# A change to a kernel

A Trainium2 kernel in raw Bass. Each change is traced through the code before it is run; then its result is given, and at the end why.

## The inputs

From the reference program:

~~~python
kernel_name = 'mk_decoder_preln_d1_seqx_r4_24f6f0'
~~~

The reference program's inputs, by name, type and shape:

~~~text
x: float32 [2, 1024, 256]
ctx_1024: float32 [2, 77, 256]
L0_attn_qkv_w: float32 [256, 768]
L0_attn_qkv_b: float32 [768]
L0_attn_out_w: float32 [256, 256]
L0_attn_out_b: float32 [256]
L0_attn_g_attn: float32 [256]
L0_attn_b_attn: float32 [256]
L0_attn_g1: float32 [256]
L0_attn_b1: float32 [256]
L0_attn_g2: float32 [256]
L0_attn_b2: float32 [256]
L0_attn_w_ctx: float32 [256, 256]
L0_attn_w_x: float32 [256, 256]
L0_attn_b_inl: float32 [256]
L0_attn_ff_w1: float32 [256, 1024]
L0_attn_ff_b1: float32 [1024]
L0_attn_ff_w2: float32 [1024, 256]
L0_attn_ff_b2: float32 [256]
L0_xattn_Wq: float32 [256, 256]
L0_xattn_bq: float32 [256]
L0_xattn_Wk: float32 [256, 256]
L0_xattn_bk: float32 [256]
L0_xattn_Wv: float32 [256, 256]
L0_xattn_bv: float32 [256]
L0_xattn_Wo: float32 [256, 256]
L0_xattn_bo: float32 [256]
L0_ffn_W_in: float32 [2040, 256]
L0_ffn_b_in: float32 [2040]
L0_ffn_W_out: float32 [256, 2040]
~~~

## The kernel

This version passes the check below. Parts that the changes do not touch are left out, as marked.

~~~python
from contextlib import ExitStack
import concourse.bass as bass
from concourse import mybir
F32 = mybir.dt.float32
F32R = mybir.dt.float32r
BF16 = mybir.dt.bfloat16
ALU = mybir.AluOpType
ACT = mybir.ActivationFunctionType
AX_X = mybir.AxisListType.X
P = 128
BATCH, SEQ, D = 2, 1024, 256
TOK = BATCH * SEQ
KT = D // P
CH = 512
NCH = TOK // CH
# ... lines 16 to 21 left out
NITER, DT = 8, 0.1
WPIECE = (KT * FF + FT * D) // NITER
TREES, DEPTH = 8, 7
# ... lines 25 to 27 left out
WT = 2 * P * KT + 2 * D
# ... lines 29 to 44 left out
def layer(nc, a, out_t):
    r3 = nc.dram_tensor("r3", (ITS, HT, SEQ), F32).ap()
    xr3 = nc.dram_tensor("xr3", (BATCH * KT, HT, SEQ), F32).ap()
    ctx = ExitStack()
    with ctx:
        def sb(name, shape, dt=F32, stack=ctx):
            return stack.enter_context(nc.sbuf_tensor(name, shape, dt))
        def with_low(name, shape, stack=ctx):
# ... lines 53 to 58 stand in the diff
        pflat = psum[:].rearrange("p b n -> p (b n)")
        def bank(i, n=CH):
            return psum[:, i, 0:n]
        def tok(t, k, c):
            return t[:, k, bass.ds(c * CH, CH)]
        vec = sb("vec", [P, NVEC])
        mean_w = sb("mean_w", [P, P])
        ident = sb("ident", [P, P])
        ident_b = sb("ident_b", [P, P], BF16)
        caus_f = sb("caus_f", [P, P])
        causal_b = sb("causal_b", [P, P], BF16)
        vbias = sb("vbias", [P, D])
        same_head = caus_f
        b1_scaled = sb("b1_scaled", [P, KT])
# ... lines 73 to 78 stand in the diff
        wide = sb("wide", [P, KT, TOK])
        part_max = sb("part_max", [P, 32, SEQ // P])
        row_max = sb("row_max", [P, 32])
        neg_max = sb("neg_max", [32, 2, P], F32R)
        xrow_max = sb("xrow_max", [P, 2, 32])
        rs1 = xrow_max[:, 0, 0:NCH * 2 * TPC].rearrange("p (c w t) -> p c w t", c=NCH, w=2)
        s_w3 = ExitStack()
        w3 = sb("w3", [P, KT, 3 * D], F32, s_w3)
# ... lines 87 to 92 left out
        s_self = ExitStack()
# ... lines 94 to 100 left out
        k1 = sb("k1", [P, 2, 4, SEQ], F32R, s_self)
        k2 = sb("k2", [P, 2, 2, 2, SEQ], F32R, s_self)
        vq = sb("vq", [P, 2, SEQ // P, 4, 32], F32, s_self)
        s_self.close()
        s_w3.close()
        s_decide = ExitStack()
        decide = sb("decide", [P, 2, CH], BF16, s_decide)
        s_decide.close()
# ... lines 109 to 114 stand in the diff
        xrecip = sb("xrecip", [P, BATCH * KT, SEQ // HD])
        wt_bias = sb("wt_bias", [P, TREES, 2])
        s_tree = ExitStack()
        silu = sb("silu", [P, 2, 2, CH], F32, s_tree)
        masked, masked_lo = with_low("masked", [P, 2, 2, CH], s_tree)
        masked_hi = sb("masked_hi", [P, 2, 2, CH], F32, s_tree)
        s_tree.close()
        s_xq2 = ExitStack()
        xq2 = sb("xq2", [P, 3, 2, SEQ], F32R, s_xq2)
        s_xq2.close()
# ... lines 125 to 128 left out
        xvbias = early[:, 1, 0:D]
        sel_f = early[:, 1, D:2 * D]
        wx01 = early[:, 1, 2 * D:4 * D].rearrange("p (k n) -> p k n", k=KT)
        s_scan = ExitStack()
        attn_o = sb("attn_o", [P, KT, TOK], F32, s_scan)
        s_scan.close()
        nrm_hi = sb("nrm_hi", [P, NCH, KT, CH])
        def tree_weights(name, stack):
            raw, low = with_low(name, [P, 2, WT], stack)
            high = sb(f"{name}_hi", [P, 2, WT], F32, stack)
            return [(raw[:, i], low[:, i], high[:, i]) for i in range(2)]
        s_late = ExitStack()
        xq_b = [None] * BATCH
        xq_b[0] = sb("xq_b0", [P, 2, KT, SEQ], F32, s_late)
# ... lines 143 to 148 stand in the diff
        act_u = sb("act_u", [P, KT, TOK], F32, s_scan)
        s_scan.close()
        s_late = ExitStack()
        xprob = sb("xprob", [P, 2, 2, 2, CH], F32, s_late)
        xq_b[1] = sb("xq_b1", [P, 2, KT, SEQ], F32, s_late)
        quot_b = [sb(f"quot_b{b}", [P, 2, KT, SEQ], F32, s_late) for b in range(BATCH)]
        s_late.close()
        late_w = [tree_weights(f"wt{i}", s_late) for i in (3, 1, 2)]
        tree_w += late_w[1] + late_w[2] + late_w[0]
        s_late.close()
        hid, hid_lo = with_low("hid", [P, FT, CH])
# ... lines 160 to 166 stand in the diff
        c_in, w_in3, w_out3, w_late, x0_in, out_st = [
            sem(n) for n in ("c_in", "w_in3", "w_out3", "w_late", "x0_in", "out_st")]
        zeros_set, ones_set, blank_set = sem("zeros_set"), sem("ones_set"), sem("blank_set")
        wt_bias_in = sem("wt_bias_in")
        consts, wx01_ready = sem("consts"), sem("wx01_ready")
        class Norm:
            total, mean, d_ready, sq, sqs, var, sd, rs, bc = [
                sem(f"ln_{s}") for s in ("total", "mean", "d_ready", "sq", "sqs", "var", "sd", "rs", "bc")]
            def __init__(self, at, src, ready, per, d, bank, signals, gain=None, plus=0,
# ... lines 176 to 178 left out
                self.at = at * NCH
                self.out, self.scaled, self.hi = [sem(f"ln{at + 1}_{n}") if n in signals else None
# ... lines 181 to 185 left out
        res1, res2, res4, res5 = sem("res1"), sem("res2"), sem("res4"), sem("res5")
        ln1 = Norm(0, nrm, None, 0, res, lambda c: (0, 1, 4, 4)[c], ("out", "scaled"),
                   scratch=prob[:].rearrange("p a b c n -> p (a b c n)").rearrange("p (k t) -> p k t", k=KT))
        ln2 = Norm(1, res, res1, 1, nrm, lambda c: 5 + c % 2, ("scaled",), "g1",
                   scratch=x0)
        ln3 = Norm(2, res, res2, 2, nrm, lambda c: (0, 5, 6, 7)[c], ("out", "scaled", "hi"), "g2")
        ln4 = Norm(3, res, res4, 2, nrm, lambda c: 6 + c % 2, ("out",), plus=2)
        ln5 = Norm(4, res, res5, 2, nrm, lambda c: (7, 5, 3, 3)[c], ("out", "scaled", "hi"),
                   late=lambda c: (7, 3, 3, 3)[c])
        xl_bc, xl_scaled, b1_set, mean_in, vec_in = [
            sem(n) for n in ("xl_bc", "xl_scaled", "b1_set", "mean_in", "vec_in")]
        qk_ps, qk_hi, qk_raw, qk_lo, v_ps, v_done, keys_one = [
            sem(n) for n in ("qk_ps", "qk_hi", "qk_raw", "qk_lo", "v_ps", "v_done", "keys_one")]
        mx_ps, mx_free, mx_row, mx_turned, mx_neg = [
            sem(n) for n in ("mx_ps", "mx_free", "mx_row", "mx_turned", "mx_neg")]
        st_ps, prob_ready, prob_masked, vq_ready, pv_ps, o_done = [
            sem(n) for n in ("st_ps", "prob_ready", "prob_masked", "vq_ready", "pv_ps", "o_done")]
        k1_first = sem("k1_first")
        k1_in, q2k2_in, neg_in, sum_in = [[sem(f"{n}{i}") for i in range(2)] for n in ("k1_in", "q2k2_in", "neg_in", "sum_in")]
        num_in = [[sem(f"num_in{b}{i}") for i in range(2)] for b in range(BATCH)]
# ... lines 206 to 211 stand in the diff
        xmx_ps, xmx_free, xst_ps, xprob_ready, xpv_ps, xo_done = [
            sem(n) for n in ("xmx_ps", "xmx_free", "xst_ps", "xprob_ready", "xpv_ps", "xo_done")]
        xq2_in = [sem(f"xq2_in{i}") for i in range(3)]
        xnum_in, xsum_in = [[sem(f"{n}{i}") for i in range(2)] for n in ("xnum_in", "xsum_in")]
        xrec, xrec_st, xden_in = sem("xrec"), sem("xrec_st"), sem("xden_in")
        part_set, xspread, xden_ps = sem("part_set"), sem("xspread"), sem("xden_ps")
        attn_ready, op_ps, ctx_ready = sem("attn_ready"), sem("op_ps"), sem("ctx_ready")
        y_ready, z_ps, u_ready, lag_ready, c_ps, c_ready, z_set = [
            sem(n) for n in ("y_ready", "z_ps", "u_ready", "lag_ready", "c_ps", "c_ready", "z_set")]
        wff_in, wff_h, wff_l, ff1_ps, gelu, hid_h, hid_l, ff2_ps, x0_added = [sem(n) for n in (
            "wff_in", "wff_h", "wff_l", "ff1_ps", "gelu", "hid_h", "hid_l", "ff2_ps", "x0_added")]
        xattn_ready, xo_ps = sem("xattn_ready"), sem("xo_ps")
        lg_ps, silu_ready, dec_ready, cnt_ps, msk_ready, msk_h, msk_l, out_ps, tree_out, wt_h, wt_l = [
            sem(n) for n in ("lg_ps", "silu_ready", "dec_ready", "cnt_ps", "msk_ready", "msk_h", "msk_l", "out_ps",
                             "tree_out", "wt_h", "wt_l")]
        wt_in = [sem(f"wt_in{i}") for i in range(2)]
# ... lines 228 to 275 left out
        def cols_of(c):
            return slice(c * CH, (c + 1) * CH)
        def rounded(t):
            return t.bitcast(F32R)
        def three(pe, out, w_hi, w_lo, x_hi, x_lo, start, stop):
            pe.matmul(out, rounded(w_hi), rounded(x_hi), start=start, stop=False)
            pe.matmul(out, rounded(w_hi), rounded(x_lo), start=False, stop=False)
            return pe.matmul(out, rounded(w_lo), rounded(x_hi), start=False, stop=stop)
# ... lines 284 to 293 left out
        STEPS = TREES * NCH
        by_batch = [range(b * NCH // BATCH, (b + 1) * NCH // BATCH) for b in range(BATCH)]
# ... lines 296 to 299 left out
        UNITS = 2 * NCH
        SCAN = [(0, 0), (0, 1)] + [at for n in range(1, NITER) for at in ((n, 0), (n - 1, 2), (n, 1), (n - 1, 3))] \
            + [(NITER - 1, 2), (NITER - 1, 3)]
        AGAIN = [(n, c) for n, c in SCAN if n < NITER - 1]
        def done_at(n, u):
            return 2 * SCAN.index((n, u // 2)) + u % 2 + 1
        def again_at(n, u):
            return 2 * AGAIN.index((n, u // 2)) + u % 2 + 1
        def unit_at(u):
            return slice((u // 2) * CH, (u // 2 + 1) * CH)
        def state(n):
            return (nrm, act_u)[n % 2]
# ... lines 312 to 317 left out
        def pieces_in(n):
            return range(2 * n - 2, 2 * n) if 1 <= n <= NITER // 2 else range(0)
        def norm_beside(c):
            return (ln3, 2) if c == 0 else (ln4, c - 1)
        def context_bank(m):
            return psum[:, 4, m * D:m * D + BATCH * CTXP]
        def cross(n):
            return n // 4, n // 2 % 2, n % 2
        def xq_part(c, m, part):
            return xq_b[c // 2][:, part, m, c % 2 * CH:(c % 2 + 1) * CH]
# ... lines 328 to 341 left out
        def part(j):
# ... lines 343 to 360 left out
        def _(sp):
            for c in range(NCH):
                sp.dma_start(nrm[:, :, c * CH:(c + 1) * CH], a["xT"][:, :, c * CH:(c + 1) * CH]).then_inc(x_in[c], 16)
# ... lines 364 to 390 left out
            def pack_self(n):
# ... lines 392 to 394 left out
                for h in range(4):
                    sp.dma_start(nrm[64 * qd + HD * h:64 * qd + HD * h + HD, m, b * SEQ:(b + 1) * SEQ],
# ... lines 397 to 431 left out
                if n >= 2 and n % 2 == 0:
                    spread_self(n // 2 - 1)
                if n + 1 < XQUADS:
                    load_neg_max(n + 1)
            pack_self(XQUADS - 1)
            spread_self(ITS - 1)
            sp.wait_ge(attn_ready, NCH)
# ... lines 439 to 447 stand in the diff
                    rows = slice(32 * pair, 32 * pair + 32)
                    sp.dma_start(xk_raw[32 * r:32 * r + 32, :, pair, :], (xk_lo if r == 1 else xk_hi)[rows])\
                        .then_inc(xk_in, 16)
            def load_q(n, at):
                b, m, qd = cross(n)
                for r in range(3):
                    for p in range(2):
# ... lines 455 to 478 left out
            for n in range(XQUADS):
                if n + 1 < XQUADS:
                    load_neg(n + 1)
                if n + 2 < XQUADS:
                    b, m, qd = cross(n + 2)
                    sp.wait_ge(xq_free, 2 * (2 * b + 1) + m + 1)
                    if n == 0:
                        sp.wait_ge(ff1_ps, FT * NCH)
# ... lines 487 to 507 left out
            for c in range(NCH - 1):
                sp.wait_ge(tree_out, c + 2)
                sp.dma_start(out_t[:, :, c * CH:(c + 1) * CH], res[:, :, c * CH:(c + 1) * CH]).then_inc(out_st, 16)
            for m in range(KT):
                sp.wait_ge(tree_out, NCH + m + 1)
                sp.dma_start(out_t[:, m, cols_of(NCH - 1)], res[:, m, cols_of(NCH - 1)]).then_inc(out_st, 16)
            sp.wait_ge(out_st, 16 * (NCH + 1))
        @block.gpsimd
        def _(pool):
# ... lines 517 to 530 left out
            def qk_low(c, t):
                pool.wait_ge(qk_raw, qk_at(c, t) + 1)
                at = slice(c % 2 * CH, (c % 2 + 1) * CH)
                pool.tensor_tensor(nat_lo[:, t, at].bitcast(F32R), nat_lo[:, t, at], nat_hi[:, t, at], ALU.subtract)\
                    .then_inc(qk_lo, 1)
            def copy_values(n):
# ... lines 537 to 540 left out
                pool.tensor_tensor(vq[:, qd, :, :, 0:HD],
                                   values[:, 2 * b + m, :, 64 * qd:64 * qd + 64].rearrange("p t (h d) -> p t h d", h=4),
                                   vbias[:, at].rearrange("p (o h d) -> p o h d", o=1, h=4)
                                   .to_broadcast([P, SEQ // P, 4, HD]), ALU.add).then_inc(vq_ready, 1)
# ... lines 545 to 555 left out
                            pool.affine_select(out=blk, in_=blk, compare_op=ALU.is_ge, fill=0.0, base=0,
                                               pattern=[[0, 2], [1, P]], channel_multiplier=-1)\
                                .then_inc(prob_masked, 1)
                    if s == 4 and n + 1 < XQUADS:
                        pool.wait_ge(v_done, 4 * place(n + 1)[0] + 4)
                        copy_values(n + 1)
                    if qk_tile_of(n, s):
                        qk_low(*qk_tile_of(n, s))
# ... lines 564 to 570 stand in the diff
            pool.wait_ge(w_late, 16 * 4)
            pool.tensor_copy(sel[:], sel_f).then_inc(xkeys, 1)
            def split_weights(i):
                pool.wait_ge(wt_in[i % 2], 16 * (i // 2) + 16)
                pool.tensor_copy(rounded(hi_of(i)), raw_of(i)).then_inc(wt_h, 1)
                pool.wait_ge(wt_h, i + 1)
                pool.tensor_tensor(rounded(lo_of(i)), raw_of(i), hi_of(i), ALU.subtract).then_inc(wt_l, 1)
            pool.wait_ge(x0_in, 16)
            for c in range(NCH):
                pool.wait_ge(ln3.d_ready, 2 * (ln3.at + c) + 2)
                for m in range(KT):
                    pool.tensor_tensor(res[:, m, cols_of(c)], res[:, m, cols_of(c)], x0[:, m, cols_of(c)], ALU.add)\
                        .then_inc(x0_added, 1)
            pool.wait_ge(xk_hi_s, KT)
            pool.wait_ge(c_ps, UNITS)
            for h in range(P // HD):
                ins = pool.tensor_scalar(kbd[:, h, :].rearrange("p (k n) -> p k n", k=KT), xk_hi, v_("hmask", h),
                                         None, ALU.mult)
# ... lines 589 to 591 left out
            for j in range(2):
                ins = pool.tensor_scalar(xk2[0:XROWS + 2, j].rearrange("p m s n -> p (m s) n"),
                                         xk_raw[0:XROWS + 2].rearrange("p m s n -> p (m s) n"),
                                         v_("jmask", j, XROWS + 2), None, ALU.mult)
# ... lines 596 to 605 left out
            def widen(i):
                pool.wait_ge(part_set, 1)
                pool.wait_ge(xrec, i + 1)
                pool.tensor_tensor(quot_b[0][:, 1, i, :].rearrange("p (s n) -> p s n", s=HD),
                                   xrecip[:, i, :].rearrange("p (o n) -> p o n", o=1).to_broadcast([P, HD, SEQ // HD]),
                                   own_part[:].rearrange("p (s o) -> p s o", o=1).to_broadcast([P, HD, SEQ // HD]),
                                   ALU.mult).then_inc(xspread, 1)
# ... lines 613 to 623 left out
        def _(act):
# ... lines 625 to 630 left out
            def square(L):
                def chunk(c):
# ... lines 633 to 635 left out
                    act.activation(L.square(c), L.d[:, :, cols_of(c)], ACT.Square).then_inc(L.sq, 1)
                return chunk
            def deviation(L):
                def chunk(c):
                    act.wait_ge(L.var, L.at + c + 1)
# ... lines 641 to 645 left out
            def both_deviations(c):
                act.wait_ge(ln1.var, c + 1)
# ... lines 648 to 651 left out
            def first_bias(c):
                for k in range(KT):
                    act.wait_ge(ln1.scaled, 2 * c + k + 1)
                    act.activation(nrm[:, k, cols_of(c)], nrm[:, k, cols_of(c)], ACT.Identity, bias=v_("b_attn", k))\
# ... lines 656 to 666 left out
            def keep_values(u):
                b, tt = u // 4, 2 * (u % 4)
                act.wait_ge(v_ps, u + 1)
                act.activation(values[:, 2 * b:2 * b + 2, tt:tt + 2, :],
                               bank(2 + u % 2).rearrange("p (t k f) -> p k t f", t=2, k=KT), ACT.Copy).then_inc(v_done, 1)
# ... lines 672 to 698 left out
            def read_out(n, c):
# ... lines 700 to 705 left out
                act.activation(stage[:, qd, c * CH:(c + 1) * CH], bank(4), ACT.Copy).then_inc(o_done, 1)
            for n in range(XQUADS):
# ... lines 708 to 719 left out
                if n == 4:
                    act.wait_ge(qk_ps, len(QK_TILES))
                    for i, w in enumerate(("wo", "wctx", "wx")):
                        act.dma_start(w3[:, :, i * D:(i + 1) * D], a[w]).then_inc(w_out3, 16)
            read_out(XQUADS - 1, 1)
            def attention_out(c):
                for m in range(KT):
                    act.wait_ge(op_ps, 2 * c + m + 1)
                    act.activation(attn_o[:, m, cols_of(c)], bank(out_bank(c, m)), ACT.Identity, bias=v_("bo", m))\
                        .then_inc(ctx_ready, 1)
            def first_state(c):
                for k in range(KT):
                    act.wait_ge(b1_set, 1)
                    act.wait_ge(ln2.scaled, 2 * c + k + 1)
                    act.activation(nrm[:, k, cols_of(c)], nrm[:, k, cols_of(c)], ACT.Identity,
                                   bias=b1_scaled[:, k:k + 1], scale=1 / (DT * DT)).then_inc(begun, 1)
            def context_term(c):
                act.wait_ge(c_ps, 2 * c + 2)
                act.wait_ge(res1, c + 1)
                for m in range(KT):
                    act.activation(attn_o[:, m, cols_of(c)], bank(2 * c + m), ACT.Identity, bias=v_("binl", m))\
                        .then_inc(c_ready, 1)
            def drive(n, u):
                act.wait_ge(z_ps, done_at(n, u // 2 * 2 + 1))
                if n > 0:
                    act.wait_ge(lag_ready, again_at(n - 1, u))
                if n == 0:
                    act.activation(state(n + 1)[:, u % 2, unit_at(u)], bank(u), ACT.Tanh, bias=v_("binl", u % 2))\
                        .then_inc(u_ready, 1)
                else:
                    act.activation(state(n + 1)[:, u % 2, unit_at(u)], bank(u), ACT.Tanh).then_inc(u_ready, 1)
            def set_context(n, u):
                act.wait_ge(u_ready, done_at(n, u))
                act.activation(bank(u), attn_o[:, u % 2, unit_at(u)], ACT.Copy).then_inc(z_set, 1)
            def drive_chunk(n, c):
                for u in (2 * c, 2 * c + 1):
                    drive(n, u)
# ... lines 757 to 762 stand in the diff
            deviation(ln2)(0)
            square(ln2)(1)
            context_term(0)
            attention_out(2)
            first_state(0)
            deviation(ln2)(1)
            context_term(1)
            square(ln2)(2)
            attention_out(3)
            first_state(1)
            deviation(ln2)(2)
            square(ln2)(3)
# ... lines 775 to 787 stand in the diff
                    context_term(3)
                if (n, c) == (1, NCH - 1):
                    act.wait_ge(wff_in, 16)
                if c == NCH - 1:
                    for i in pieces_in(n):
                        act.activation(rounded(wff_hi[:, piece(i)]), wff[:, piece(i)], ACT.Copy).then_inc(wff_h, 1)
                if (n, c) == (NITER - 1, 1):
                    square(ln3)(0)
                if (n, c) == (NITER - 1, 2):
                    deviation(ln3)(0)
            def third_high(c):
                for k in range(KT):
                    act.wait_ge(ln3.scaled, 2 * c + k + 1)
                    act.activation(rounded(nrm_hi[:, c, k, :]), nrm[:, k, cols_of(c)], ACT.Identity,
# ... lines 802 to 811 left out
            def xq_high(c, m):
                act.wait_ge(xq_ps, 2 * c + m + 1)
                act.wait_ge(x0_added, 2 * NCH)
                act.activation(rounded(xq_part(c, m, 0)), bank(xq_bank(c)), ACT.Identity, bias=v_("xbq", m))\
# ... lines 816 to 818 left out
            for c in range(NCH):
                norm, nc = norm_beside(c)
                for m in range(FT + 1):
                    if m < FT:
# ... lines 823 to 825 left out
                        act.activation(hid[:, m, :], bank(ff1_bank(m)), ACT.Gelu, bias=v_("ffb1", m)).then_inc(gelu, 1)
# ... lines 827 to 830 left out
                    for i in hidden_after(c, m):
                        act.wait_ge(gelu, FT * c + i + 5)
                        act.activation(rounded(hid_hi[:, i, :]), hid[:, i, :], ACT.Copy).then_inc(hid_h, 1)
# ... lines 834 to 859 left out
            def cross_out(g):
# ... lines 861 to 866 left out
                act.activation(stage[:, n % 2, g % 2 * CH:(g % 2 + 1) * CH], bank(4), ACT.Copy).then_inc(xo_done, 1)
# ... lines 868 to 872 left out
            def tree_high(c):
                if c >= 2:
                    act.wait_ge(lg_ps, TREES * (c - 1))
                for k in range(KT):
                    act.wait_ge(ln5.out, 2 * c + k + 1)
                    act.activation(rounded(tree_hi[:, c % 2, k]), nrm[:, k, cols_of(c)], ACT.Copy).then_inc(ln5.hi, 1)
# ... lines 879 to 899 left out
            act.wait_ge(wt_bias_in, 16)
            def activate(st):
# ... lines 902 to 905 left out
                for half in range(2):
                    act.activation(silu[:, st.buf, half, :], bank(logit_bank(st.g, half)), ACT.Silu,
                                   bias=wt_bias[:, st.tree, half:half + 1]).then_inc(silu_ready, 1)
            def high_part(st):
# ... lines 910 to 912 left out
                act.activation(rounded(masked_hi[:, st.buf]), masked[:, st.buf], ACT.Copy).then_inc(msk_h, 1)
# ... lines 914 to 922 left out
        def _(dve):
            def total(L):
                def chunk(c):
                    dve.wait_ge(*((x_in[c], 16) if L.ready is None else (L.ready, L.per * (c + 1) + L.plus)))
                    if L.at + c >= 2:
                        dve.wait_ge(L.mean, L.at + c - 1)
                    dve.tensor_tensor(L.sum_of(0, c), L.src[:, 0, cols_of(c)], L.src[:, 1, cols_of(c)], ALU.add)\
                        .then_inc(L.total, 1)
                return chunk
            def center(L):
                def chunk(c):
                    dve.wait_ge(L.mean, L.at + c + 1)
                    for k in range(KT):
                        dve.tensor_tensor(L.d[:, k, cols_of(c)], L.src[:, k, cols_of(c)], bank(L.bank(c)), ALU.subtract)\
                            .then_inc(L.d_ready, 1)
                return chunk
            def total_squares(L):
                def chunk(c):
                    dve.wait_ge(L.sq, L.at + c + 1)
                    if L.at + c >= 2:
                        dve.wait_ge(L.var, L.at + c - 1)
                    dve.tensor_tensor(L.sum_of(1, c), L.square(c)[:, 0], L.square(c)[:, 1], ALU.add).then_inc(L.sqs, 1)
# ... lines 945 to 952 left out
            def scale(L):
                def chunk(c):
                    dve.wait_ge(L.bc, L.at + c + 1)
                    for k in range(KT):
                        at, r = nrm[:, k, cols_of(c)], bank(L.late(c))
                        if L.gain:
                            dve.scalar_tensor_tensor(at, at, v_(L.gain, k), r, ALU.mult, ALU.mult).then_inc(L.scaled, 1)
                        else:
                            dve.tensor_tensor(at, at, r, ALU.mult).then_inc(L.out, 1)
# ... lines 962 to 965 left out
            def scale_twice(c):
                dve.wait_ge(ln1.bc, c + 1)
                dve.wait_ge(vec_in, 16)
                for k in range(KT):
                    dve.scalar_tensor_tensor(nrm[:, k, cols_of(c)], res[:, k, cols_of(c)], v_("g_attn", k),
                                             bank(ln1.bank(c)), ALU.mult, ALU.mult).then_inc(ln1.scaled, 1)
            def scale_once(c):
                dve.wait_ge(xl_bc, c + 1)
                for k in range(KT):
                    at = res[:, k, cols_of(c)]
                    dve.tensor_tensor(at, at, bank(5 + c % 3), ALU.mult).then_inc(xl_scaled, 1)
            def maximum(n, u):
# ... lines 978 to 981 left out
                if i == kt and not masked_in_psum(n, u):
                    for p in range(2):
                        for j in range(2):
                            at = (2 * p + j) * P
                            ins = dve.tensor_tensor_reduce(
                                psum[:, 5 + unit_slot[n, u] % 3, at:at + P],
                                psum[:, 5 + unit_slot[n, u] % 3, at:at + P], caus_f[:], 1.0, -3e38,
                                ALU.add, ALU.max, accum_out=part_max[:, 16 * j + 8 * p + i, kt:kt + 1])
# ... lines 990 to 999 left out
            def negate(n):
# ... lines 1001 to 1003 left out
                dve.tensor_scalar(neg_max[:, n % 2, :], bank(5 + turn_slot[n] % 3, P)[0:32], -1.0, None, ALU.mult)\
# ... lines 1005 to 1009 left out
            def normalize(c):
# ... lines 1011 to 1014 left out
                num = nrm[:, :, cols_of(c)]
                dve.tensor_tensor(num, num, den[:, KT * b:KT * b + KT, at], ALU.mult).then_inc(attn_ready, 1)
# ... lines 1017 to 1065 left out
            for c in range(NCH):
                scale_once(c)
            dve.tensor_scalar(b1_scaled[:], vec[:, VEC["b1"][0]:VEC["b1"][0] + KT], 1 / (DT * DT), None, ALU.mult)\
                .then_inc(b1_set, 1)
            invert_sums(ITS - 1)
            def add_attention(c):
                dve.wait_ge(ctx_ready, 2 * c + 2)
                at = cols_of(c)
                dve.tensor_tensor(res[:, :, at], attn_o[:, :, at], res[:, :, at], ALU.add).then_inc(res1, 1)
            def add_state(c):
                for m in range(KT):
                    dve.wait_ge(y_ready, done_at(NITER - 1, 2 * c + m))
                    at = res[:, m, cols_of(c)]
                    dve.scalar_tensor_tensor(at, nrm[:, m, cols_of(c)], DT * DT, at, ALU.mult, ALU.add).then_inc(res2, 1)
            def third_low(c):
                for k in range(KT):
                    dve.wait_ge(ln3.hi, 2 * c + k + 1)
                    dve.scalar_tensor_tensor(rounded(nrm_lo[:, k, cols_of(c)]), nrm[:, k, cols_of(c)], v_("b2", k),
                                             nrm_hi[:, c, k, :], ALU.add, ALU.subtract).then_inc(ln3.out, 1)
            def advance(n, u):
                now, nxt = state(n)[:, u % 2, unit_at(u)], state(n + 1)[:, u % 2, unit_at(u)]
                dve.wait_ge(u_ready, done_at(n, u))
                if n == 0:
                    dve.scalar_tensor_tensor(nxt, now, 1 - DT * DT, nxt, ALU.mult, ALU.add).then_inc(y_ready, 1)
                else:
                    dve.wait_ge(lag_ready, again_at(n - 1, u))
                    dve.scalar_tensor_tensor(nxt, lag[:, u % 2, unit_at(u)], DT - 1, nxt, ALU.mult, ALU.add)\
                        .then_inc(y_ready, 1)
            def look_back(n, u):
                dve.wait_ge(y_ready, done_at(n, u))
                dve.scalar_tensor_tensor(lag[:, u % 2, unit_at(u)], state(n + 1)[:, u % 2, unit_at(u)],
                                         -(2 - DT - DT * DT) / (1 - DT), state(n)[:, u % 2, unit_at(u)],
                                         ALU.mult, ALU.add).then_inc(lag_ready, 1)
            def split_low(i):
                dve.wait_ge(wff_h, i + 1)
                dve.tensor_tensor(rounded(wff_lo[:, piece(i)]), wff[:, piece(i)], wff_hi[:, piece(i)], ALU.subtract)\
                    .then_inc(wff_l, 1)
            def context_values():
                dve.wait_ge(xk_hi_s, KT)
                for m in range(KT):
                    dve.scalar_tensor_tensor(xk_lo[:, m, :].bitcast(F32R), context_bank(m), v_("xbk", m),
                                             xk_hi[:, m, :], ALU.add, ALU.subtract).then_inc(xk_free, 1)
                for b in range(BATCH):
                    dve.wait_ge(xv_ps, b + 1)
                    dve.wait_ge(zeros_set, 5)
                    dve.tensor_tensor(xvq[0:CTX, b, :, 0:HD], bank(6 + b, D)[0:CTX].rearrange("p (h d) -> p h d", d=HD),
                                      xvbias[0:CTX, :].rearrange("p (h d) -> p h d", d=HD), ALU.add).then_inc(xv_done, 1)
            def advance_chunk(n, c):
                for u in (2 * c, 2 * c + 1):
                    advance(n, u)
            def look_back_chunk(n, c):
                for u in (2 * c, 2 * c + 1):
                    look_back(n, u)
            add_attention(0)
            total(ln2)(0)
            center(ln2)(0)
            add_attention(1)
            total(ln2)(1)
            total_squares(ln2)(0)
            normalize(2)
            center(ln2)(1)
            invert(ln2)(0)
            normalize(3)
            total_squares(ln2)(1)
# ... lines 1130 to 1133 left out
            center(ln2)(2)
            total_squares(ln2)(2)
            scale(ln2)(1)
            add_attention(3)
            total(ln2)(3)
            invert(ln2)(2)
            center(ln2)(3)
            scale(ln2)(2)
            total_squares(ln2)(3)
            invert(ln2)(3)
            advance_chunk(0, 0)
            advance_chunk(0, 1)
            scale(ln2)(3)
            look_back_chunk(0, 0)
            look_back_chunk(0, 1)
            for n, c in SCAN[2:]:
                if (n, c) == (NITER - 1, 1):
                    center(ln3)(0)
                if (n, c) == (NITER - 1, 3):
                    invert(ln3)(0)
                    scale(ln3)(0)
                    third_low(0)
                advance_chunk(n, c)
                if n < NITER - 1:
                    look_back_chunk(n, c)
                if c == NCH - 1:
                    for i in pieces_in(n):
                        split_low(i)
                if (n, c) == (NITER - 1, 0):
                    add_state(0)
                    total(ln3)(0)
                if (n, c) == (NITER - 1, 1):
                    total_squares(ln3)(0)
                if (n, c) == (NITER - 2, 3):
                    add_state(1)
# ... lines 1169 to 1175 left out
            def xq_low(c, m):
                dve.wait_ge(xq_hi_s, 2 * c + m + 1)
                dve.scalar_tensor_tensor(rounded(xq_part(c, m, 1)), bank(xq_bank(c)), v_("xbq", m),
                                         xq_part(c, m, 0), ALU.add, ALU.subtract).then_inc(xq_free, 1)
# ... lines 1180 to 1185 left out
            def cross_neg(n):
# ... lines 1187 to 1190 left out
                dve.tensor_scalar(neg_max[:, n % 2, :], bank(slot_bank(at), P)[0:32], -1.0, None, ALU.mult)\
                    .then_inc(xmx_free, 1)
            def head_tables():
                dve.tensor_reduce(own_part[:], ident[:].rearrange("p (h s) -> p s h", s=HD), AX_X, ALU.add)\
# ... lines 1195 to 1199 left out
            for c in range(NCH):
# ... lines 1201 to 1207 left out
                for m in range(FT):
                    dve.wait_ge(hid_h, FT * c + m + 1)
                    dve.tensor_tensor(rounded(hid_lo[:, m, :]), hid[:, m, :], hid_hi[:, m, :], ALU.subtract)\
# ... lines 1211 to 1245 left out
                for m in range(KT):
                    at = res[:, m, cols_of(c)]
                    dve.scalar_tensor_tensor(at, bank(4 + m), v_("ffb2", m), at, ALU.add, ALU.add).then_inc(res4, 1)
            def add_cross(c, m):
                dve.wait_ge(xo_ps, 2 * c + m + 1)
                at = res[:, m, cols_of(c)]
                dve.scalar_tensor_tensor(at, bank(xo_bank(c, m)), v_("xbo", m), at, ALU.add, ALU.add).then_inc(res5, 1)
# ... lines 1253 to 1257 left out
            def normalize_part(j):
                c, m = part(j)
# ... lines 1260 to 1262 left out
                num = quot_b[0][:, 0, m, cols_of(c)]
                dve.tensor_tensor(num, num, bank(7), ALU.mult).then_inc(xattn_ready, 1)
            def normalize_cross(c):
# ... lines 1266 to 1269 left out
                dve.tensor_tensor(num, num, den, ALU.mult).then_inc(xattn_ready, 1)
            def tree_low(c):
                at = cols_of(c)
                for k in range(KT):
                    dve.wait_ge(ln5.hi, 2 * c + k + 1)
                    dve.tensor_tensor(rounded(nrm_lo[:, k, at]), nrm[:, k, at], tree_hi[:, c % 2, k], ALU.subtract)\
# ... lines 1276 to 1330 left out
            dve.wait_ge(wt_bias_in, 16)
            def decisions(st):
# ... lines 1333 to 1335 left out
                dve.tensor_scalar(decide[:, st.buf, :], bank(logit_bank(st.g, 0)), wt_bias[:, st.tree, 0:1], 0.0,
                                  ALU.add, ALU.is_gt).then_inc(dec_ready, 1)
            def mask(st):
# ... lines 1339 to 1342 left out
                dve.scalar_tensor_tensor(masked[:, st.buf], psum[:, 4:6, :], 0.0, silu[:, st.buf],
                                         ALU.is_equal, ALU.mult).then_inc(msk_ready, 1)
                dve.wait_ge(msk_h, st.g + 1)
                dve.tensor_tensor(rounded(masked_lo[:, st.buf]), masked[:, st.buf], masked_hi[:, st.buf], ALU.subtract)\
                    .then_inc(msk_l, 1)
            def add_out(st):
                if st.tree < TREES - 1:
                    return
                if st.g < STEPS - 1:
                    dve.wait_ge(out_ps, st.g + 1)
                    dve.tensor_tensor(res[:, :, st.at], psum[:, 6:8, :], res[:, :, st.at], ALU.add).then_inc(tree_out, 1)
                    return
                for m in range(KT):
                    dve.wait_ge(out_ps, STEPS + m)
                    dve.tensor_tensor(res[:, m, st.at], bank(6 + m), res[:, m, st.at], ALU.add).then_inc(tree_out, 1)
# ... lines 1358 to 1378 left out
        def _(pe):
# ... lines 1380 to 1389 left out
            def mean(L):
                def chunk(c):
                    pe.wait_ge(L.total, L.at + c + 1)
                    if L is ln1 and c == 3:
# ... lines 1394 to 1396 left out
            def variance(L):
                def chunk(c):
# ... lines 1399 to 1402 left out
                    mm.then_inc(L.var, 1)
# ... lines 1404 to 1421 left out
            def qk_projection(c, t):
# ... lines 1423 to 1428 left out
                for k in range(KT):
                    pe.wait_ge(ln1.out, 2 * c + k + 1)
                    mm = pe.matmul(qk_bank(c, t), w3[:, k, t * P:(t + 1) * P], nrm[:, k, cols_of(c)],
                                   start=k == 0, stop=k == 1)
                mm.then_inc(qk_ps, 1)
            def values_of(u):
# ... lines 1435 to 1437 left out
                for t in range(2):
                    for k in range(KT):
                        at = (2 * u + t) * P
                        mm = pe.matmul(bank(2 + u % 2)[:, t * D:(t + 1) * D], nrm[:, k, at:at + P],
                                       w3[:, k, 2 * D:3 * D], start=k == 0, stop=k == 1)
                mm.then_inc(v_ps, 1)
            def unit(n, u):
# ... lines 1445 to 1460 left out
                mm = pe.matmul(heads, rounded(nat_hi[:, m, i * P:(i + 1) * P]), k1[:, qd, :, kt * P:(kt + 1) * P],
# ... lines 1462 to 1550 left out
            for n in range(XQUADS):
# ... lines 1552 to 1558 left out
                for s in range(SSTEPS):
# ... lines 1560 to 1565 left out
                    if n == XQUADS - 1 and s % 2 == 0 and s < 2 * NCH:
# ... lines 1567 to 1574 left out
            def out_project(c):
# ... lines 1576 to 1578 left out
                for m in range(KT):
                    for k in range(KT):
                        mm = pe.matmul(bank(out_bank(c, m)), w3[:, k, m * P:(m + 1) * P], nrm[:, k, cols_of(c)],
# ... lines 1582 to 1584 left out
            def context_part(c):
                pe.wait_ge(ctx_ready, 2 * c + 2 if c < 2 else 2 * NCH)
                if c >= 2:
                    pe.wait_ge(ln2.scaled, 2 * (c + 1))
                for m in range(KT):
                    for k in range(KT):
                        mm = pe.matmul(bank(2 * c + m), w3[:, k, D + m * P:D + (m + 1) * P], attn_o[:, k, cols_of(c)],
                                       start=k == 0, stop=k == 1)
                    mm.then_inc(c_ps, 1)
            def xq_projection(c, m):
                pe.wait_ge(ln4.out, 2 * c + 2)
                pe.wait_ge(xq_free, 2 * c + m)
                for k in range(KT):
                    mm = pe.matmul(bank(xq_bank(c)), wx4[:, k, m * P:(m + 1) * P], nrm[:, k, cols_of(c)],
                                   start=k == 0, stop=k == 1)
                mm.then_inc(xq_ps, 1)
            def cross_unit(n, i):
# ... lines 1602 to 1608 left out
                else:
                    pe.wait_ge(gelu, FT * NCH + 4)
                pe.matmul(bank(slot_bank(at), 4 * CTXP).rearrange("q (h k) -> q h k", h=4),
                          rounded(xq_b[b][:, 0, m, i * P:(i + 1) * P]),
# ... lines 1613 to 1639 left out
            def denominators(j):
                c, m = part(j)
# ... lines 1642 to 1647 left out
                pe.matmul(bank(7), same_head[:], quot_b[0][:, 1, m, cols_of(c)],
                          start=True, stop=True).then_inc(xden_ps, 1)
            def cross_project(c, m):
# ... lines 1651 to 1654 left out
                    pe.wait_ge(ln5.out, 4)
                else:
                    pe.wait_ge(res5, 2 * c + m)
                for k in range(KT):
                    mm = pe.matmul(bank(xo_bank(c, m)), wx4[:, k, 3 * D + m * P:3 * D + (m + 1) * P],
                                   quot_b[c // 2][:, 0, k, c % 2 * CH:(c % 2 + 1) * CH], start=k == 0, stop=k == 1)
                mm.then_inc(xo_ps, 1)
            def advance(n, c):
# ... lines 1663 to 1675 stand in the diff
            mean(ln2)(0)
            context_part(0)
            mean(ln2)(1)
            variance(ln2)(0)
            out_project(2)
            spread_out(ln2)(0)
            variance(ln2)(1)
# ... lines 1683 to 1688 left out
            pe.wait_ge(wx01_ready, 1)
# ... lines 1690 to 1699 left out
            for n, c in SCAN[3:]:
                advance(n, c)
                if (n, c) == (NITER - 1, 1):
                    mean(ln3)(0)
                if (n, c) == (NITER - 1, 2):
                    variance(ln3)(0)
            spread_out(ln3)(0)
            pe.wait_ge(u_ready, UNITS * NITER - 2)
            mean(ln3)(1)
            pe.wait_ge(w_late, 16 * 4)
            for m in range(KT):
                for k in range(KT):
                    mm = pe.matmul(context_bank(m), wx4[:, k, D + m * P:D + (m + 1) * P], ctx_t[:, k, :],
                                   start=k == 0, stop=k == 1)
                mm.then_inc(xk_ps, 1)
            pe.wait_ge(u_ready, UNITS * NITER)
            for b in range(BATCH):
                for k in range(KT):
                    mm = pe.matmul(bank(6 + b, D)[0:CTX], ctx_t[:, k, b * CTXP:b * CTXP + CTX], wx4[:, k, 2 * D:3 * D],
# ... lines 1719 to 1733 left out
            pe.wait_ge(wff_l, NITER)
            for c in range(NCH):
                norm, nc = norm_beside(c)
                pe.wait_ge(ln3.out, 2 * c + 2)
                for m in range(FT):
                    pe.wait_ge(gelu, FT * c + m + 1)
                    for k in range(KT):
                        at = slice(k * FF + m * P, k * FF + (m + 1) * P)
                        mm = three(pe, bank(ff1_bank(m)), wff_hi[:, at], wff_lo[:, at], nrm_hi[:, c, k, :],
                                   nrm_lo[:, k, cols_of(c)], k == 0, k == KT - 1)
# ... lines 1744 to 1758 left out
                for k in range(FT):
                    pe.wait_ge(hid_l, FT * c + k + 1)
                    for m in range(KT):
                        at = slice(KT * FF + k * D + m * P, KT * FF + k * D + (m + 1) * P)
                        mm = three(pe, bank(4 + m), wff_hi[:, at], wff_lo[:, at], hid_hi[:, k, :], hid_lo[:, k, :],
# ... lines 1764 to 1780 left out
            for g in range(2 * XQUADS):
# ... lines 1782 to 1792 left out
                if g == 0:
                    pe.wait_ge(res4, 2 * NCH + 2)
# ... lines 1795 to 1868 left out
            def outputs(st):
# ... lines 1870 to 1873 left out
                for m in range(KT):
                    for half in range(2):
                        o = 2 * P * KT + half * D + m * P
# ... lines 1877 to 1881 left out
            def last_norm(g):
# ... lines 1883 to 1887 left out
                if g == 8:
                    pe.wait_ge(res5, 2 * NCH)
# ... lines 1890 to 1898 left out
INS = ["xT", "vec", "ident", "causal", "mean_w", "wqkv", "vbias", "wo", "wctx", "wx", "wff", "wx4", "wt", "wtb",
       "sel", "ctxT", "xvbias"]
def kernel(**inp):
# ... lines 1902 to 1905 left out
    def tiles(w):
        return w.reshape(-1, P, w.shape[1]).transpose(1, 0, 2)
    def cols(v):
        return v.reshape(-1, P).T
    A, X, T = "L0_attn_", "L0_xattn_", "L0_ffn_"
# ... lines 1911 to 1921 left out
    vec = {"bqk": cols(qkv_b[:2 * D]), "bo": cols(f[A + "out_b"]), "binl": cols(f[A + "b_inl"]),
# ... lines 1923 to 1932 left out
    wout = f[T + "W_out"].T.reshape(TREES, NODES, D)
    wt = np.zeros((TREES, P, WT), np.float32)
    wtb = np.ones((P, TREES, 2), np.float32)
    wtb[:INNER, :, 0], wtb[:, :, 1] = bin2[:, :INNER].T, bin2[:, INNER:].T
    into = wt[:, :, :2 * P * KT].reshape(TREES, P, KT, 2 * P)
    into[..., :INNER], into[..., P:] = win[..., :INNER], win[..., INNER:]
    wt[:, :INNER, 2 * P * KT:2 * P * KT + D], wt[:, :, 2 * P * KT + D:WT] = wout[:, :INNER], wout[:, INNER:]
    context = np.concatenate([f["ctx_1024"], f["ctx_1024"][:, -1:]], 1).reshape(BATCH * CTXP, D)
    q, k = np.arange(P)[:, None], np.arange(P)[None]
    arrays = {
        "xT": tiles(f["x"].reshape(TOK, D).T),
# ... lines 1944 to 1946 left out
        "mean_w": np.full((P, P), 1.0 / D, np.float32),
        "wqkv": tiles(f[A + "qkv_w"]),
        "vbias": np.tile(qkv_b[None, 2 * D:], (P, 1)),
# ... lines 1950 to 1952 left out
        "wt": wt, "wtb": wtb,
# ... lines 1954 to 1957 left out
    for n in INS:
        arr = np.ascontiguousarray(arrays[n])
        feed[f"in_{n}"] = arr
        aps[n] = nc.dram_tensor(f"in_{n}", arr.shape, mybir.dt.from_np(arr.dtype), kind="ExternalInput").ap()
# ... lines 1962 to 1964 left out
    return np.ascontiguousarray(r.results[0]["out_t"].transpose(2, 1, 0).reshape(BATCH, SEQ, D))
~~~

## The check

Each version is built for the chip and then run in the instruction-level simulator with its race detector on. The run must end, and the outputs must be finite and agree with the reference within bounds. A version can fail by a data race, a semaphore race, a deadlock, NaN or inf, wrong values, a read of memory that it has not written, or a refusal by the build. The simulator fills memory that was never written with NaN and refuses most reads of bytes that still belong to an earlier tile. The race detector takes semaphore waits and drains, with what follows from them, as order. Queue order serves between TensorE's matmuls and transposes, except in the row-tile case below; on another engine it does not order a compute instruction's write after an earlier compute instruction's read, whatever the distance. It also counts as data races, when nothing orders them, two engines on one PSUM bank and 32-partition quadrant, reads included; two matmuls from different row tiles of one tiling mode into one bank and quadrant; and two Pool instructions in which different Q7 cores both read or both write the same 16 partitions, the cores being counted from each operand's start partition. A wait on an engine's compute instruction covers its earlier compute instructions. Most reads of SBUF or PSUM bytes last written under another tensor's name are refused, padding included.

## Change 1, to the kernel above

~~~diff
--- before.py
+++ after.py
@@ -53,6 +53,9 @@
             with ExitStack() as low_stack:
                 low = sb(f"{name}_lo", shape, F32, low_stack)
             return sb(name, shape, F32, stack), low
+        def lent(name, shape):
+            with ExitStack() as lent_stack:
+                return sb(name, shape, F32, lent_stack)
         def sem(name):
             return ctx.enter_context(nc.semaphore(name))
         psum = ctx.enter_context(nc.psum_tensor("psum", [P, 8, CH], F32))
@@ -73,6 +76,7 @@
         own_part = sb("own_part", [P, HD])
         res = sb("res", [P, KT, TOK])
         nrm, nrm_lo = with_low("nrm", [P, KT, TOK])
+        y_lows = [None, lent("y_lo1", [P, 4, CH])]
         stage = sb("stage", [P, QUADS, SEQ])
         sd = sb("sd", [P, 2, 2, TPC])
         rs = sb("rs", [P, 2, 2, TPC])
@@ -109,6 +113,10 @@
         kbd = sb("kbd", [P, P // HD, KT * CK], F32R)
         wx4 = sb("wx4", [P, KT, 4 * D])
         sel = sb("sel", [P, 2 * P], BF16)
+        s_scan = ExitStack()
+        wx_hi = sb("wx_hi", [P, KT, D], F32, s_scan)
+        wx_lo = sb("wx_lo", [P, KT, D], F32, s_scan)
+        s_scan.close()
         xk2 = sb("xk2", [P, 2, KT, 4, CK], F32R)
         xvq = sb("xvq", [P, BATCH, KT * P // HD, 32])
         xsums = sb("xsums", [P, BATCH * KT, SEQ // HD])
@@ -143,6 +151,7 @@
         s_late.close()
         tree_w = tree_weights("wt0", s_late)
         s_late.close()
+        y_hi = lent("y_hi", [P, 8, CH])
         x0 = sb("x0", [P, KT, TOK])
         s_scan = ExitStack()
         lag = sb("lag", [P, KT, TOK], F32, s_scan)
@@ -160,7 +169,10 @@
         hid_hi = sb("hid_hi", [P, FT, CH])
         wff, wff_lo = with_low("wff", [P, KT * FF + FT * D])
         wff_hi = sb("wff_hi", [P, KT * FF + FT * D])
+        y_lows[0] = lent("y_lo0", [P, 4, CH])
         tree_hi = sb("tree_hi", [P, 2, KT, CH])
+        def y_lo(u):
+            return y_lows[u // 4][:, u % 4, :]
         xk_raw = stage[:].rearrange("p h n -> p (h n)")[:, 0:KT * 4 * CK]\
             .rearrange("p (m s n) -> p m s n", m=KT, s=4)
         x_in = [sem(f"x_in{c}") for c in range(NCH)]
@@ -206,6 +218,8 @@
         rec, rec_st = sem("rec"), sem("rec_st")
         den_in = [sem(f"den_in{b}") for b in range(BATCH)]
         begun = sem("begun")
+        wx_set, y_low = sem("wx_set"), sem("y_low")
+        y_high = [sem(f"y_high{m}") for m in range(KT)]
         xq_ps, xq_hi_s, xq_free, xk_ps, xk_hi_s, xk_free, xv_ps, xv_done = [
             sem(n) for n in ("xq_ps", "xq_hi_s", "xq_free", "xk_ps", "xk_hi_s", "xk_free", "xv_ps", "xv_done")]
         xk_in, xkeys = sem("xk_in"), sem("xkeys")
@@ -439,9 +453,9 @@
             sp.dma_start(wff[:], a["wff"]).then_inc(wff_in, 16)
             for t, n in ((wx4[:], "wx4"), (ctx_t, "ctxT"), (sel_f, "sel"), (xvbias, "xvbias")):
                 sp.dma_start(t, a[n]).then_inc(w_late, 16)
-            sp.wait_ge(ln2.var, ln2.at + NCH)
+            sp.dma_start(wt_bias[:], a["wtb"]).then_inc(wt_bias_in, 16)
+            sp.wait_ge(z_ps, UNITS * NITER)
             sp.dma_start(x0[:], a["xT"]).then_inc(x0_in, 16)
-            sp.dma_start(wt_bias[:], a["wtb"]).then_inc(wt_bias_in, 16)
             sp.wait_ge(xk_free, KT)
             for r in range(3):
                 for pair in range(4):
@@ -564,7 +578,19 @@
             pool.wait_ge(w_out3, 48)
             pool.wait_ge(attn_ready, NCH)
             pool.tensor_scalar(wx01[:], w3[:, :, 2 * D:3 * D], DT * DT, None, ALU.mult).then_inc(wx01_ready, 1)
+            pool.wait_ge(wx01_ready, 1)
+            pool.tensor_copy(rounded(wx_hi[:]), wx01).then_inc(wx_set, 1)
+            pool.wait_ge(wx_set, 1)
+            pool.tensor_tensor(rounded(wx_lo[:]), wx01, wx_hi[:], ALU.subtract).then_inc(wx_set, 1)
             pool.memset(xvq[:], 1.0).then_inc(zeros_set, 1)
+            def state_low(n, u):
+                pool.wait_ge(y_high[u % 2], again_at(n, u // 2 * 2 + 1) // 2)
+                pool.tensor_tensor(rounded(y_lo(u)), state(n + 1)[:, u % 2, unit_at(u)], y_hi[:, u, :], ALU.subtract)\
+                    .then_inc(y_low, 1)
+            for n, c in AGAIN:
+                for u in (2 * c, 2 * c + 1):
+                    state_low(n, u)
+            pool.wait_ge(z_ps, UNITS * NITER)
             pool.wait_ge(zeros_set, 5)
             pool.memset(xk_raw[XROWS:XROWS + 2], 1.0).then_inc(zeros_set, 1)
             pool.wait_ge(zeros_set, 6)
@@ -757,6 +783,11 @@
             def set_chunk(n, c):
                 for u in (2 * c, 2 * c + 1):
                     set_context(n, u)
+            def high_chunk(n, c):
+                for u in (2 * c, 2 * c + 1):
+                    act.wait_ge(y_ready, done_at(n, u))
+                    act.activation(rounded(y_hi[:, u, :]), state(n + 1)[:, u % 2, unit_at(u)], ACT.Copy)\
+                        .then_inc(y_high[u % 2], 1)
             attention_out(0)
             attention_out(1)
             square(ln2)(0)
@@ -775,13 +806,19 @@
             deviation(ln2)(3)
             drive_chunk(0, 0)
             set_chunk(0, 0)
+            high_chunk(0, 0)
             drive_chunk(0, 1)
             set_chunk(0, 1)
+            high_chunk(0, 1)
             first_state(2)
             context_term(2)
             first_state(3)
-            for n, c in SCAN[2:]:
+            for (n, c), behind in zip(SCAN[2:], [None] + SCAN[2:]):
                 drive_chunk(n, c)
+                if behind in AGAIN[:-1]:
+                    high_chunk(*behind)
+                if (n, c) == AGAIN[-1]:
+                    high_chunk(n, c)
                 if n < NITER - 1:
                     set_chunk(n, c)
                 if (n, c) == (1, 0):
@@ -1663,13 +1700,22 @@
                 if n == 0:
                     pe.wait_ge(begun, 2 * c + 2)
                     pe.wait_ge(c_ready, 2 * c + 2)
-                else:
-                    pe.wait_ge(y_ready, done_at(n - 1, 2 * c + 1))
-                    pe.wait_ge(z_set, again_at(n - 1, 2 * c + 1))
+                    for m in range(KT):
+                        for k in range(KT):
+                            mm = pe.matmul(bank(2 * c + m), wx01[:, k, m * P:(m + 1) * P], nrm[:, k, cols_of(c)],
+                                           start=False, stop=k == 1, skip_group_check=True)
+                        mm.then_inc(z_ps, 1)
+                    return
+                pe.wait_ge(wx_set, 2)
+                pe.wait_ge(y_low, again_at(n - 1, 2 * c + 1))
+                pe.wait_ge(z_set, again_at(n - 1, 2 * c + 1))
                 for m in range(KT):
-                    for k in range(KT):
-                        mm = pe.matmul(bank(2 * c + m), wx01[:, k, m * P:(m + 1) * P], state(n)[:, k, cols_of(c)],
-                                       start=False, stop=k == 1, skip_group_check=True)
+                    for part in range(3):
+                        for k in range(KT):
+                            w = (wx_lo if part == 2 else wx_hi)[:, k, m * P:(m + 1) * P]
+                            y = y_lo(2 * c + k) if part == 1 else y_hi[:, 2 * c + k, :]
+                            mm = pe.matmul(bank(2 * c + m), rounded(w), rounded(y), start=False,
+                                           stop=part == 2 and k == 1, skip_group_check=True)
                     mm.then_inc(z_ps, 1)
             out_project(0)
             out_project(1)
~~~

### Trace

1. The hunks in order.
- `lent`: allocates an SBUF tensor and frees it at once, so the next allocation lies on the same bytes, as `with_low` does.
- `y_lows[1]` ("y_lo1", [P,4,512] fp32, 8 KiB per partition) is placed before `stage`, so it aliases `stage`.
- `wx_hi`, `wx_lo` ([P,2,256], 2 KiB each) alias the head of `xk2`.
- `y_hi` ([P,8,512], 16 KiB) aliases `x0` ([P,2,2048], 16 KiB).
- `y_lows[0]` (8 KiB) aliases `tree_hi` ([P,2,2,512], 8 KiB); `y_lo(u)` takes u 0..3 from y_lo0 and u 4..7 from y_lo1.
- New semaphores `wx_set`, `y_low`, `y_high0`, `y_high1`.
- SP: the `x0` load now waits on `z_ps >= 64`; the `wt_bias` load moves ahead of it; the `ln2.var` wait goes.
- Pool: splits `wx01` into hi and lo, runs `state_low` over `AGAIN`, then waits `z_ps >= 64`.
- ACT: `high_chunk` writes `y_hi`; calls are added to the scan loop.
- PE `advance`: n = 0 as before; n > 0 uses three-part F32R matmuls on `y_hi`, `y_lo`.

2. Space. Every new tensor is freed at once and is no larger than what follows: `xk2` is [P,2,2,4,CK] F32R, 64·CK bytes, at least 4 KiB for CK >= 64; otherwise it runs into `xvq`. CK's line is left out. The high-water mark does not grow.

3. Counts. SCAN has 32 entries: index 0 (0,0), 1 (0,1), 2 (1,0), 3 (0,2), 4 (1,1), 5 (0,3), 6 (2,0), ..., 26 (7,0), 27 (6,2), 28 (7,1), 29 (6,3), 30 (7,2), 31 (7,3). AGAIN drops n = 7: 28 entries, last (6,3). ACT order of `high_chunk`: (0,0), (0,1), then one behind: at (0,2) high (1,0); at (1,1) high (0,2); at (6,2) behind (7,0) is not in AGAIN; at (7,1) high (6,2); at (6,3) behind (7,1) is skipped and high (6,3) runs; at (7,2) behind (6,3) is excluded by `[:-1]`. Each AGAIN entry once, in AGAIN order. `state_low` waits `y_high[u % 2] >= (2·idx + 2)//2 = idx + 1`: the matching copy. PE waits `y_low >= again_at(n-1, 2c+1) = 2·idx + 2`: both lows. `z_ps` ends at 2·32 = 64 = `UNITS * NITER`. The counts agree.

4. Deadlock? `high_chunk(0,0)` needs `y_ready >= 2` from DVE `advance_chunk(0, 0)`, which needs only `u_ready` from drive (0,0), earlier on ACT; the DVE steps ahead of it need ACT steps up to `deviation(ln2)(3)`, also earlier. `drive_chunk(1,0)` needs PE advance (1,0), needing `y_low >= 2`, fed by high (0,0). PE advance (2,0) (index 6) needs high (1,0), issued at index 3. PE (7,2) needs high (6,2), issued at (7,1); PE (7,3) needs high (6,3). Every high waits on a DVE advance of an earlier or equal index, whose drive is already issued. Pool is blocked until `z_ps >= 64`; its later work (`sel`, `x0_added`) is wanted after the scan. DVE's `xvq` wait on `zeros_set >= 5` is fed by the memset, still ahead of the loop. No cycle in the printed lines.

5. Reuse of `y_hi[:, u]`. high (n,c) overwrites what PE advance (n,c) and Pool low (n-1,c) read. ACT waited `z_ps >= done_at(n, 2c+1)` in `drive`, which covers both PE groups; PE had waited on `y_low`, so the Pool read is covered too. Pool's write of `y_lo(u)` at (n,c) follows `y_high`, hence the same `z_ps` wait.

6. Writes of `state` after the new readers. state(n+1) of unit u is next written by drive (n+2,u), which follows `z_ps` for (n+2,c), hence `y_low` for (n+1,c), a later Pool instruction than low (n,c); a wait covers earlier ones. The ACT read in high (n,c) precedes that Pool low through `y_high`. PE no longer waits on `y_ready`, but no longer reads `state(n)`. At n = 0, PE reads `nrm`, and drive (1,u) writes it after `z_ps` for (1,c), later on TensorE. Ordered.

7. `y_hi` against `x0`. `ln2` has `scratch=x0`: ACT `square(ln2)(c)` writes it, DVE `total_squares(ln2)(c)` reads it. First write of `y_hi[:, 0]` is high (0,0), after `y_ready >= 1` from DVE `advance_chunk(0, 0)`, which stands after `total_squares(ln2)(3)` and, for TensorE's reads in `mean` and `variance`, after `invert(ln2)(3)` on DVE, so all x0 reads are covered. The ACT write `square(ln2)(3)` is covered through `L.sq`. Nothing reads ln2's scratch later. The `x0` load waits `z_ps >= 64`: the last PE read, and through `y_low >= 56` the last Pool read and ACT write. That also implies the dropped `ln2.var` wait. `x0_in` then gates the Pool add.

8. Does delaying SP block anything? After `x0` SP waits on `xk_free`, which follows `xk_ps`, issued after the whole scan on PE. `wt_bias` is not aliased in printed lines, and the load follows `attn_ready >= NCH`.

9. `y_lo1` against `stage`. First write: low (0,2). `stage` was read by the `pack_self` DMAs into `nrm`; `normalize` consumes those, and Pool waits `attn_ready >= NCH` before the split. The waits inside `normalize` are left out, but it reads the packed numerators and `den`, which is made from the packed sums, so it has to follow those DMAs. After the scan: the `xk_raw` memset follows Pool's `z_ps >= 64`, the `xk_raw` DMAs follow SP's. `xk_raw` rows read by Pool are `0:XROWS + 2`; rows 0..95 come by DMA, rows XROWS..XROWS+1 by memset. With XROWS = 96 all are rewritten under `stage` after the y_lo1 writes; the constant is left out. Whether `stage` is the norm scratch for `sum_of` or `square` of ln3 is in left-out lines.

10. `y_lo0` against `tree_hi`. `tree_high` writes [:, c % 2, k] in full before `tree_low` reads, long after `z_ps`. `square(ln3)(0)` runs at (7,1), while (6,3), (7,2), (7,3) still use `y_hi` 4..7 and y_lo1. `ln3` has no `scratch`, and the default buffer is left out; `wide` ([P,KT,TOK]) is printed and not aliased by the change.

11. `wx_hi`/`wx_lo` against `xk2`. Pool writes `xk2[0:XROWS + 2]` after its `z_ps` wait. Only those rows are written; reads are left out. `xk2` was allocated outside any overlay before, so no earlier user is displaced. If the overlay reached `xvq`, the memset after the split would destroy it; `context_bank` spans BATCH·CTXP columns within 256, and `kbd` uses KT·CK, so CK of 64 or more is likely, but unshown.

12. Pool ordering and cores. copy after `wx01_ready >= 1`, subtract after `wx_set >= 1`; all operands start at partition 0, so each Q7 core keeps its own 16 partitions. No PSUM operand on Pool. F32R outputs from Pool and ACT into fp32 tensors feed matmuls whose two operands are both `rounded`. `wx_set >= 2` is reached by two ordered increments; `y_high` per half has one incrementer.

13. Accumulation. `start=False` onto the seed from `set_context`, gated by `z_set`. The Trainium skill, "PSUM — Partial Sum Buffer", says ScalarE writes leave the written-bits alone; they stay set since `context_part`, with no new `start=True` added. Bank u: ACT copy, then `z_set`, then PE; `drive` reads after the group ends. Sum is hi·hi + hi·lo + lo·hi over k = 0,1, with `y` unit 2c+k holding state[:, k, chunk c]: correct indices, dropping only lo·lo.

14. Forecast. No fault follows from the printed lines. The riskiest new accesses are the `y_hi` writes over `x0`, closed by `act.wait_ge(y_ready, done_at(n, u))` and `sp.wait_ge(z_ps, UNITS * NITER)`, and y_lo1 over `stage`, closed by Pool's `attn_ready` and `z_ps` waits. Residual risk is a race or stale-name read in omitted lines. The version should pass.

Verdict before the run: it passes the check (chance of passing: 66 in 100).

### Result

The version passed the check. It also gave the right result on a Trainium2 chip.

## Why change 1 passed

A near version was refused by the build:

~~~text
ValueError: I-877: Engine Pool is invalid for TensorScalarPtr instruction. Must be DVE. A scalar_tensor_tensor runs only on the Vector engine (DVE), and the compiler refuses the program. Use nc.vector.scalar_tensor_tensor
  line 1992, in kernel: layer(nc, aps, out)
  line 520, in layer: @block.gpsimd
  line 594, in _: look_back(n, u)
  line 590, in look_back: pool.scalar_tensor_tensor(lag[:, u % 2, unit_at(u)], nxt, -(2 - DT - DT * DT) / (1 - DT), now,
~~~

From that version to this one (the hunks that bear on the fault; 14 others are left out):

~~~diff
--- before.py
+++ after.py
@@ -575,4 +584,12 @@
             pool.tensor_tensor(rounded(wx_lo[:]), wx01, wx_hi[:], ALU.subtract).then_inc(wx_set, 1)
             pool.memset(xvq[:], 1.0).then_inc(zeros_set, 1)
+            def state_low(n, u):
+                pool.wait_ge(y_high[u % 2], again_at(n, u // 2 * 2 + 1) // 2)
+                pool.tensor_tensor(rounded(y_lo(u)), state(n + 1)[:, u % 2, unit_at(u)], y_hi[:, u, :], ALU.subtract)\
+                    .then_inc(y_low, 1)
+            for n, c in AGAIN:
+                for u in (2 * c, 2 * c + 1):
+                    state_low(n, u)
+            pool.wait_ge(z_ps, UNITS * NITER)
             pool.wait_ge(zeros_set, 5)
             pool.memset(xk_raw[XROWS:XROWS + 2], 1.0).then_inc(zeros_set, 1)
@@ -585,12 +602,4 @@
                 pool.wait_ge(wt_h, i + 1)
                 pool.tensor_tensor(rounded(lo_of(i)), raw_of(i), hi_of(i), ALU.subtract).then_inc(wt_l, 1)
-            def look_back(n, u):
-                now, nxt = state(n)[:, u % 2, unit_at(u)], state(n + 1)[:, u % 2, unit_at(u)]
-                pool.wait_ge(y_ready, done_at(n, u))
-                pool.scalar_tensor_tensor(lag[:, u % 2, unit_at(u)], nxt, -(2 - DT - DT * DT) / (1 - DT), now,
-                                          ALU.mult, ALU.add).then_inc(lag_ready, 1)
-            for n, c in AGAIN:
-                for u in (2 * c, 2 * c + 1):
-                    look_back(n, u)
             pool.wait_ge(x0_in, 16)
             for c in range(NCH):
@@ -1114,8 +1129,9 @@
                     dve.scalar_tensor_tensor(nxt, lag[:, u % 2, unit_at(u)], DT - 1, nxt, ALU.mult, ALU.add)\
                         .then_inc(y_ready, 1)
-            def low_part(n, u):
-                dve.wait_ge(y_high, again_at(n, u))
-                dve.tensor_tensor(rounded(y_lo[:, u, :]), state(n + 1)[:, u % 2, unit_at(u)], y_hi[:, u, :], ALU.subtract)\
-                    .then_inc(y_low, 1)
+            def look_back(n, u):
+                dve.wait_ge(y_ready, done_at(n, u))
+                dve.scalar_tensor_tensor(lag[:, u % 2, unit_at(u)], state(n + 1)[:, u % 2, unit_at(u)],
+                                         -(2 - DT - DT * DT) / (1 - DT), state(n)[:, u % 2, unit_at(u)],
+                                         ALU.mult, ALU.add).then_inc(lag_ready, 1)
             def split_low(i):
                 dve.wait_ge(wff_h, i + 1)
~~~

The change adds two elementwise jobs for each unit of an `AGAIN` entry, the high-part copy on ScalarE and the low-part subtraction; both versions share `look_back` and the subtraction between DVE and Pool. The near version moved `look_back` to Pool as `pool.scalar_tensor_tensor(lag[:, u % 2, unit_at(u)], nxt, ...)` and put `low_part` on DVE. The build refused it at I-877.

The rule comes from the message: a `scalar_tensor_tensor` runs only on the Vector engine. The Trainium skill, "GPSIMD Engine Reference", describes `tensor_tensor` on that engine and does not say anything of `scalar_tensor_tensor`.

This version swaps the two jobs. `look_back` stays `dve.scalar_tensor_tensor`. Pool gets `state_low`, a plain `pool.tensor_tensor(rounded(y_lo(u)), ..., y_hi[:, u, :], ALU.subtract)` with SBUF operands that start at partition 0.

The move puts the subtraction on an engine that needs its own order. `pool.wait_ge(y_high[u % 2], again_at(n, u // 2 * 2 + 1) // 2)` asks for the entry's index in `AGAIN` plus 1, from 1 to 28, which is the matching ScalarE copy. `pool.wait_ge(z_ps, UNITS * NITER)`, value 64, holds Pool's later writes to `xk_raw` and `xk2` until TensorE has finished reading the lent bytes. A version without these waits was not run. The refusal shows only the engine rule, since that version never produced a program.

The trace in hindsight. Steps 3 to 7 decided it; the counts 32, 28, 56 and 64 recount correctly. Step 12 tested Pool's operands but not which instruction kinds Pool accepts, the point that refused the near version.

Step 11 is false in "allocated outside any overlay before": `xk2` is allocated after `s_self.close()` and `s_w3.close()`, so it follows freed self-attention buffers and likely lies on their bytes; `pool.wait_ge(attn_ready, NCH)` precedes the `wx_hi` write. Step 8 errs the same way in "`wt_bias` is not aliased in printed lines": `wt_bias` is also allocated after those two stacks close and likely lies on self-attention bytes; its load follows `sp.wait_ge(attn_ready, NCH)`.

Steps 2, 9, 10 and 11 rested on left-out lines (CK, XROWS, ln3's scratch, the waits in `normalize`), and step 7's "all x0 reads" on the unprinted `sum_of`. The pass settles these doubts for the check.

To carry over. When a change shifts elementwise work from DVE to Pool, check each moved instruction's kind before its waits: the build takes this `tensor_tensor` with `ALU.subtract`, on SBUF operands that start at partition 0, on Pool and refuses `scalar_tensor_tensor` there. For a tensor laid over another, look also for stacks closed just before the allocation, since their tensors share the bytes.
